# A change to a kernel

A Trainium2 kernel in raw Bass. Each change is traced through the code before it is run; then its result is given, and at the end why.

## The inputs

The reference program's inputs, by name, type and shape:

~~~text
L0_attn_a_X: float32 [8, 256, 128]
L0_attn_a_Wq: float32 [128, 256]
L0_attn_a_Wk: float32 [128, 256]
L0_attn_a_Wv: float32 [128, 256]
L0_attn_a_Wo: float32 [256, 128]
L0_attn_a_lambda_q1: float32 [16, 8]
L0_attn_a_lambda_k1: float32 [16, 8]
L0_attn_a_lambda_q2: float32 [16, 8]
L0_attn_a_lambda_k2: float32 [16, 8]
L0_attn_a_rms_scale: float32 [16]
L0_attn_b_Wq: float32 [128, 128]
L0_attn_b_Wk: float32 [128, 128]
L0_attn_b_Wv: float32 [128, 128]
L0_attn_b_Wo: float32 [128, 128]
L0_ffn_fc1_A: float32 [32, 128, 64]
L0_ffn_fc1_B: float32 [32, 64, 512]
L0_ffn_fc2_A: float32 [32, 512, 64]
L0_ffn_fc2_B: float32 [32, 64, 128]
L0_ffn_fc1_logits: float32 [32]
L0_ffn_fc2_logits: float32 [32]
~~~

## The kernel

This version passes the check below. Parts that the changes do not touch are left out, as marked.

~~~python
from contextlib import ExitStack
import numpy as np
import concourse.bass as bass
from concourse import mybir
F32 = mybir.dt.float32
BF16 = mybir.dt.bfloat16
I32 = mybir.dt.int32
ALU = mybir.AluOpType
ACT = mybir.ActivationFunctionType
AX = mybir.AxisListType.X
P = 128
SEQS, SEQ, D = 8, 256, 128
TILES = SEQS * SEQ // P
FIRST = 1
# ... lines 15 to 20 stand in the diff
PRIMS, R = 32, 64
KR = PRIMS * R // P
LN_EPS = 1e-5
RMS_EPS = 1e-5
LIN_EPS = 1e-12
LAMBDA_INIT = 0.8
SCALE = float(1.0 / np.sqrt(DH))
# ... lines 28 to 37 left out
UMAPS = 4
UNITS = SEQS * MAPS // UMAPS
UPG = GMAPS // UMAPS
UPS = MAPS // UMAPS
SLOTS = 16
# ... lines 43 to 52 stand in the diff
    return not isinstance(value, int) or value > 0
def repeat(eng, turns, turn):
    turn(0)
    with eng.Fori(1, turns) as it:
        turn(it)
def hybrid_kernel(nc, X, Wq, Wk, Wv, Wo, lq1, lk1, lq2, lk2, rms_scale, bWq, bWk, bWv, bWo,
# ... lines 59 to 62 left out
    with ExitStack() as ctx:
        def sb(name, shape, dt=F32):
            return ctx.enter_context(nc.sbuf_tensor(name, shape, dt))
        def sem(name):
            return ctx.enter_context(nc.semaphore(name))
        ps = ctx.enter_context(nc.psum_tensor("ps", [P, 8, 512], F32))
        xs = sb("xs", [P, TILES, D])
        moments = sb("moments", [P, TILES, 2])
        stats = sb("stats", [P, TILES, 6])
# ... lines 72 to 78 stand in the diff
        ident_bf = sb("ident_bf", [P, P], BF16)
        future = sb("future", [P, P])
        future_bf = sb("future_bf", [P, 2, P], BF16)
# ... lines 82 to 112 left out
        def carve(at, shape, dt=F32, parts=P):
            n = int(np.prod(shape))
            words = n if dt == F32 else n // 2
            ap = arena[0:parts, at:at + words]
            if dt != F32:
                ap = ap.bitcast(dt)
            names = "abcdef"[:len(shape)]
            if len(shape) > 1:
                ap = ap.rearrange(f"p ({' '.join(names)}) -> p {' '.join(names)}",
                                  **{k: s for k, s in zip(names[1:], shape[1:])})
            return ap, at + words
        a1, at = carve(0, (PRIMS * R,))
        b1, at = carve(at, (KR, F))
        a2, at = carve(at, (FCH, PRIMS, R))
        b2, at = carve(at, (KR, D))
        stack23, at = carve(0, (2, 2, GMAPS, SEQ), BF16)
        vaug, at = carve(at, (2, TPS, HEADS, DV + 1))
        probs, at = carve(at, (PROBS, BANKS_U, 512))
        ot_sb, at = carve(at, (2, SEQ))
        o_sb, at = carve(at, (2, TPS, MAPS, DV + 1))
        rowmax, at = carve(at, (2, TPS, GMAPS))
        shift, at = carve(at, (2, SHIFT_ROWS, SEQ), BF16, GMAPS)
        rden, at = carve(at, (TPS, MAPS))
        rden2, at = carve(at, (TPS, HEADS))
        o1, at = carve(at, (TPS, HEADS, DV))
        o2, at = carve(at, (TPS, HEADS, DV))
# ... lines 139 to 152 stand in the diff
        def fill_stacks(pool, slot, filled, before):
            pair = float(np.array([0x3F803F80], np.uint32).view(np.float32)[0])
            q, k = (s.rearrange("p m t -> p (m t)").bitcast(F32) for s in (q_stack(slot), k_stack(slot)))
# ... lines 156 to 163 left out
        rms_in = sem("rms_in")
        fc1_a_in, fc2_b_in = sem("fc1_a_in"), sem("fc2_b_in")
        fc1_b_in = [sem(f"fc1_b_in{i}") for i in range(4)]
# ... lines 167 to 175 stand in the diff
        xnT_done = sem("xnT_done")
        proj_done = sem("proj_done")
        high_done = sem("high_done")
# ... lines 179 to 197 left out
        def load_stack(eng, g, slot):
            half = slot % 2
            seq = (g - half) // 2 if isinstance(g, int) else g
# ... lines 201 to 207 left out
        def token_moments(dve, tick, tile, n, stats_sem, aggr_sem, k, first=0, at=0):
# ... lines 209 to 220 left out
            nc.vector.tensor_scalar(moments[:, bass.ds(tile, n), :], moments_new[:, at:at + n, :], 1.0, None,
                                    op0=ALU.mult).then_inc(aggr_sem, 1)
        FGROUPS = 4 + KR
        with nc.Block() as block:
            @block.sync
            def _(sp):
# ... lines 227 to 273 left out
            def _(pool):
                nc.gpsimd.memset(eps[:], LN_EPS).then_inc(eps_done, 1)
# ... lines 276 to 302 left out
                                op=ALU.subtract).then_inc(low_done, 1)
                repeat(pool, SEQS // 2, turn)
# ... lines 305 to 316 stand in the diff
                        act.wait_ge(xT_done, b + 1)
                        nc.scalar.copy(xnT1[:, u, :], ps[:, 4 * u, 0:SEQ]).then_inc(xnT_done, 1)
                    for u in range(2):
                        b = 2 * it + u
                        if past(it):
# ... lines 322 to 339 left out
                nc.scalar.activation(lam_exp[:], lam_sum[:], ACT.Exp).then_inc(s_lame, 1)
# ... lines 341 to 345 left out
                for i in range(5, FGROUPS, 2):
# ... lines 347 to 349 left out
                    nc.scalar.activation(a2T[:, (i - 4) % 4, :], ps[:, i % 2, :], ACT.Copy,
                                         scale=mix_col[:, 1, i - 4:i - 3]).then_inc(fT_done_act, 1)
# ... lines 352 to 354 left out
            def _(dve):
                def first_moments(i):
                    dve.wait_ge(x_in[i], 16)
                    for t in range(4 * i, 4 * i + 4):
                        nc.vector.bn_stats(stats[:, t, :], xs[:, t, :]).then_inc(stats_done, 1)
# ... lines 360 to 369 stand in the diff
                        dve.wait_ge(xT_done, 2 * it)
                    for u in range(2):
                        for t in range(TPS):
                            tile = 2 * (2 * it + u) + t
                            last = nc.vector.tensor_scalar(xn1[:, u, t, :], xs[:, tile, :],
                                                           moments[:, tile, 0:1], rstd[:, bass.ds(tile, 1)],
                                                           op0=ALU.subtract, op1=ALU.mult)
                        last.then_inc(xn_done, 1)
                def split(it, u):
                    b = 2 * it + u
                    for side in range(2):
                        dve.wait_ge(high_done, 2 * b + side + 1)
                        if past(b):
                            dve.wait_ge(low_done, 2 * b)
                        nc.vector.tensor_tensor(
                            qk_rest[:, u, side, :], ps[:, 4 * u + 1 + side, :],
                            qk_parts[:, u, 2 * side:2 * side + 2, :].rearrange("p c t -> p (c t)"),
                            op=ALU.subtract).then_inc(rest_done, 1)
                    for side in range(2):
                        dve.wait_ge(rest_done, 2 * b + side + 1)
                        nc.vector.tensor_copy(
# ... lines 391 to 403 stand in the diff
                    nc.vector.tensor_reduce(out=lg_negmax[:, i:i + 1], in_=logits[:, i, :], axis=AX, op=ALU.max,
                                            negate=True).then_inc(s_lg, 1)
                for i in range(2):
                    nc.vector.tensor_tensor(lam_prod[:, i, :], lam_in[:, 2 * i, :], lam_in[:, 2 * i + 1, :],
                                            op=ALU.mult).then_inc(s_mix, 1)
                for i in range(2):
                    dve.wait_ge(s_mix, i + 1)
                    nc.vector.tensor_reduce(out=lam_sum[:, i, :],
                                            in_=lam_prod[:, i, :].rearrange("p (h d) -> p h d", d=DH),
                                            axis=AX, op=ALU.add).then_inc(s_lam, 1)
                dve.wait_ge(s_lge, 2)
                nc.vector.reciprocal(lg_inv[:], lg_sum[:]).then_inc(s_mix, 1)
                dve.wait_ge(s_mix, 3)
                for i in range(2):
                    nc.vector.tensor_scalar(mix[:, i, :], lg_exp[:, i, :], lg_inv[:, i:i + 1], None,
                                            op0=ALU.mult).then_inc(s_mix, 1)
# ... lines 420 to 428 left out
                dve.wait_ge(rms_in, 16 * P // DV)
                nc.vector.tensor_scalar(wo[:], wo_raw[:], rms_col[:, 0:1], 1.0 - LAMBDA_INIT,
                                        op0=ALU.mult, op1=ALU.mult).then_inc(wo_done, 1)
# ... lines 432 to 437 left out
                for i in [0, 1, 2, 3] + list(range(4, FGROUPS, 2)):
                    dve.wait_ge(fT_ps, i + 1)
                    if i < 4:
                        nc.vector.tensor_tensor(
                            a1T[:, 4 * i:4 * i + 4, :], ps[:, i % 2, :].rearrange("p (c d) -> p c d", c=4),
                            mix_col[:, 0, 4 * i:4 * i + 4].unsqueeze(2).to_broadcast([P, 4, P]),
                            op=ALU.mult).then_inc(fT_done, 1)
# ... lines 445 to 453 left out
            def _(pe):
# ... lines 455 to 549 left out
        o_copied = sem("o_copied")
        rden_done = sem("rden_done")
# ... lines 552 to 558 stand in the diff
        oproj_done = sem("oproj_done")
        resid_done = sem("resid_done")
        st2_done = sem("st2_done")
        mom2_done = sem("mom2_done")
        root = sem("root")
        S_BANK, T_BANK, O_BANK, M_BANK = 0, 3, 5, 7
        TAIL = UPS + 1
        TAIL_OUT = L_OPT - UPS
# ... lines 567 to 579 left out
        def seq(it, j, lag):
            return (SLOTS // UPS) * it + (j - lag) // UPS
        def shifts_before(it, j):
            return (SLOTS // UPG) * it + (j - L_SHIFT - 1) // UPG + 1
        def attend_sync(sp):
# ... lines 585 to 594 left out
            with sp.Fori(0, GROUPS // 4 - 1) as it:
                for k in range(4):
                    g = 4 * it + k
                    store_shift(g + 1, (k + 1) % 4)
                    sp.wait_ge(scoredT, BANKS_U * UPG * (g + 1))
                    load_stack(sp, 2 * (it + 1) + k // 2, k)
            for g in range(GROUPS - 4, GROUPS - 1):
                store_shift(g + 1, (g + 1) % 4)
        def attend_gpsimd(pool, amid):
# ... lines 604 to 610 stand in the diff
                        op=ALU.mult).then_inc(normed, 1)
            for started in (post, normed):
                pool.sem_inc(started, FIRST)
            for slot in (2, 3):
                fill_stacks(pool, slot, filled_23, 3 * (slot - 2))
            def emit(it, j):
                n = unit(it, j, L_EXP)
                if live(n, UNITS):
                    r = (j - L_EXP) % PROBS
                    for s in range(BANKS_U):
                        pool.wait_ge(exp_done, BANKS_U * n + s + 1)
# ... lines 622 to 634 left out
                if (j - L_DEN) % UPS == 0 and live(b, SEQS):
                    v = (j - L_DEN) // UPS % 2
                    num = o_sb[:, v].rearrange("p t (h c) d -> p (t h) c d", c=2)
                    inv = rden.rearrange("p t (h c) -> p (t h) c", c=2)
                    pool.wait_ge(rden_done, b + 1)
                    if past(b):
                        pool.wait_ge(post, FIRST + 4 * b)
                        pool.wait_ge(normed, FIRST + b)
                    nc.gpsimd.tensor_tensor(rden2, rden.rearrange("p t (h c) -> p t h c", c=2)[:, :, :, 1],
                                            lam[:].unsqueeze(1).to_broadcast([P, TPS, HEADS]),
                                            op=ALU.mult).then_inc(post, 1)
                    nc.gpsimd.tensor_tensor(o1.rearrange("p t h d -> p (t h) d"), num[:, :, 0, 0:DV],
                                            inv[:, :, 0:1].to_broadcast([P, TPS * HEADS, DV]),
                                            op=ALU.mult).then_inc(post, 1)
                b = seq(it, j, L_DIFF)
                if (j - L_DIFF) % UPS == 0 and live(b, SEQS):
                    v = (j - L_DIFF) // UPS % 2
                    num = o_sb[:, v].rearrange("p t (h c) d -> p (t h) c d", c=2)
                    pool.wait_ge(post, FIRST + 4 * b + 1)
                    nc.gpsimd.tensor_tensor(
                        o2.rearrange("p t h d -> p (t h) d"), num[:, :, 1, 0:DV],
                        rden2.rearrange("p t h -> p (t h)").unsqueeze(2).to_broadcast([P, TPS * HEADS, DV]),
                        op=ALU.mult).then_inc(post, 1)
                    pool.wait_ge(post, FIRST + 4 * b + 3)
                    nc.gpsimd.tensor_tensor(o1, o1, o2, op=ALU.subtract).then_inc(post, 1)
            turns(pool, emit, amid)
        def attend_scalar(act, amid):
            def emit(it, j):
                n = unit(it, j, L_EXP)
                g = group(it, j, L_SHIFT)
                if live(n, UNITS):
                    r = (j - L_EXP) % PROBS
                    if past(n - PROBS + 1):
                        act.wait_ge(pv_done, n - PROBS + 1)
                    for s in range(BANKS_U):
                        act.wait_ge(scoredT, BANKS_U * n + s + 1)
                        bank = T_BANK + (j - L_EXP + s) % 2
                        nc.scalar.activation(probs[:, r, s, :], ps[:, bank, :], ACT.Exp,
                                             scale=SCALE).then_inc(exp_done, 1)
                        if s == 0 and (j - L_SHIFT) % UPG == 0 and live(g, GROUPS):
# ... lines 675 to 684 stand in the diff
                    act.wait_ge(pv_done, n + 1)
                    if past(n - 1):
# ... lines 687 to 689 left out
                if live(n, UNITS):
                    u, v = (j - L_OT) % UPS, (j - L_OT) // UPS % 2
                    act.wait_ge(ott_done, n + 1)
                    b = seq(it, j, L_OT)
                    if u == 0 and past(b - 1):
                        act.wait_ge(post, FIRST + 4 * (b - 1))
                    src = ps[:, M_BANK, 0:TPS * P].rearrange("p (t m d) -> p t m d", t=TPS, m=UMAPS)
                    nc.scalar.copy(o_sb[:, v, :, UMAPS * u:UMAPS * u + UMAPS, :],
                                   src[:, :, :, 0:DV + 1]).then_inc(o_copied, 1)
                columns(it, j)
                b = seq(it, j, L_VAUG)
                if (j - L_VAUG) % UPS == 0 and live(b, SEQS):
                    if past(b - 1):
                        act.wait_ge(pv_done, UPS * (b - 1))
                    nc.scalar.copy(vaug[:, (j - L_VAUG) // UPS % 2].rearrange("p t h d -> p t (h d)"),
                                   values[:, bass.ds(TPS * b, TPS), :, :].rearrange("p t h d -> p t (h d)"))\
                        .then_inc(vaug_done, 1)
            def squares(it, j):
                b = seq(it, j, L_SQ)
                if (j - L_SQ) % UPS == 0 and live(b, SEQS):
                    act.wait_ge(post, FIRST + 4 * b + 4)
# ... lines 711 to 717 stand in the diff
                    act.wait_ge(nT_done, FIRST + b + 1)
                    nc.scalar.copy(oT.rearrange("p a b c -> p (a b c)"), ps[:, M_BANK, :])\
                        .then_inc(oT_done, 1)
            def shift_high(it, j):
                g, k = group(it, j, L_SHIFT), (j - L_SHIFT) // UPG
                act.wait_ge(maxT_done, g + 1)
                if past(g - 1):
                    act.wait_ge(shift_in[(k - 2) % 4], 32 * (it + (k - 2) // 4 + 1))
                nc.scalar.activation(shift[:, k % 2, 0, :], ps[0:GMAPS, M_BANK, 0:SEQ], ACT.Copy,
                                     scale=-1.0).then_inc(shift_hi, 1)
            turns(act, emit, amid)
        def attend_vector(dve, amid):
            for started in (ms_raw, resid_done, mom2_done, root):
                dve.sem_inc(started, FIRST)
            nc.vector.memset(ps[:, O_BANK:O_BANK + 2, 0:SEQ], 0.0).then_inc(cleared, 1)
            def shift_low(it, j):
                g = group(it, j, L_SHIFT)
                if (j - L_SHIFT) % UPG == 0 and live(g, GROUPS):
                    k = (j - L_SHIFT) // UPG
                    dve.wait_ge(shift_hi, g + 1)
                    nc.vector.scalar_tensor_tensor(
                        out=shift[:, k % 2, 1, :], in0=ps[0:GMAPS, M_BANK, 0:SEQ], scalar=-1.0,
                        in1=shift[:, k % 2, 0, :], op0=ALU.mult, op1=ALU.subtract).then_inc(shift_lo, 1)
            def residual(it, j):
                b = seq(it, j, L_OPROJ)
                if (j - L_OPROJ) % UPS == 0 and live(b, SEQS):
                    dve.wait_ge(oproj_done, b + 1)
                    x2 = xs[:, bass.ds(2 * b, 2), :].rearrange("p t d -> p (t d)")
                    nc.vector.tensor_tensor(x2, ps[:, M_BANK, 0:TPS * D], x2, op=ALU.add)\
                        .then_inc(resid_done, 1)
            def mean_squares(it, j):
                b = seq(it, j, L_MS)
# ... lines 750 to 787 stand in the diff
                    uu, gs = j % UPG, j // UPG % 2
                    for s in range(BANKS_U):
                        bank = S_BANK + s
                        dve.wait_ge(scored, BANKS_U * n + s + 1)
                        if s == 0:
                            carry_wait(dve, tick_dve)
                            for m in range(UMAPS):
                                block = ps[:, bank, m * P:(m + 1) * P]
                                at = UMAPS * uu + m
                                last = nc.vector.tensor_tensor_reduce(
                                    out=block, in0=block, in1=future[:], scale=1.0, scalar=LOWEST, op0=ALU.add,
# ... lines 799 to 805 left out
                        if s == 0:
                            shift_low(it, j)
# ... lines 808 to 820 stand in the diff
                    dve.wait_ge(o_copied, UPS * (b + 1))
# ... lines 822 to 828 stand in the diff
                    token_moments(dve, tick_dve, TPS * b, TPS, st2_done, mom2_done, b, FIRST)
            turns(dve, emit, amid)
        def attend_tensor(pe, amid):
            pe.sem_inc(nT_done, FIRST)
            def score_bank(it, j, s):
# ... lines 834 to 839 left out
                if past(n):
                    pe.wait_ge(maxed, BANKS_U * (n - 1) + s + 1)
# ... lines 842 to 854 left out
            def shifted_bank(it, j, s):
# ... lines 856 to 862 left out
                if past(BANKS_U * n + s - 1):
                    pe.wait_ge(exp_done, BANKS_U * n + s - 1)
# ... lines 865 to 895 left out
            def emit(it, j):
# ... lines 897 to 917 left out
                if live(n, UNITS):
# ... lines 919 to 924 left out
                    if (j - L_OPROJ) % UPS == 0 and live(b, SEQS):
                        pe.wait_ge(resid_done, FIRST + b + 1)
# ... lines 927 to 934 left out
                if (j - L_OPT) % UPS == 0 and live(b, SEQS):
                    pe.wait_ge(normed, FIRST + b + 1)
                    transposes_copied(it, j + 1)
                    if past(b):
                        pe.wait_ge(resid_done, FIRST + b)
# ... lines 940 to 962 left out
        BT = 4
        BLOCKS = TILES // BT
        SPB = BT // TPS
        at = 0
        hT, at = carve(at, (2, FCH, BT * P))
        f_xn, at = carve(at, (2, BT, D))
# ... lines 969 to 985 stand in the diff
        def normed_rows(act, out_tile, tile):
            return nc.scalar.activation(out_tile, xs[:, tile, :], ACT.Identity, bias=shift_ln[:, bass.ds(tile, 1)],
                                        scale=rstd[:, bass.ds(tile, 1)])
        def feed_rows_scalar(act, S, k):
            act.wait_ge(S["ln"], k + 1)
            if k >= 2:
                act.wait_ge(S["xT"], k - 1)
            for t in range(BT):
                last = normed_rows(act, f_xn[:, k % 2, t, :], BT * k + t)
            last.then_inc(S["xn"], 1)
        def feed_columns_scalar(act, S, k):
            act.wait_ge(S["xT"], k + 1)
            if k >= 2:
                act.wait_ge(S["up"], FCH * (k - 1))
            nc.scalar.copy(f_xnT[:, k % 2, :], ps[:, k % 2, :]).then_inc(S["xnT"], 1)
        def feed_gelu_scalar(act, S, k):
            if k >= 2:
                act.wait_ge(S["down"], k - 1)
            for c in range(FCH):
                act.wait_ge(S["up"], FCH * k + c + 1)
                nc.scalar.activation(hT[:, k % 2, c, :], ps[:, 2 + c, :], ACT.Gelu_apprx_tanh)\
                    .then_inc(S["gelu"], 1)
        def feed_residual_vector(dve, S, k):
            x4 = xs[:, BT * k:BT * k + BT, :].rearrange("p t d -> p (t d)")
            dve.wait_ge(S["down"], k + 1)
            nc.vector.tensor_tensor(x4, ps[:, 6 + k % 2, :], x4, op=ALU.add).then_inc(S["res"], 1)
            if S is F1:
                dve.wait_ge(S["res"], k + 1)
                token_moments(dve, tick_dve, BT * k, BT, S["st"], S["mom"], k, at=TPS)
        def feed_transpose_tensor(pe, S, k):
            pe.wait_ge(S["xn"], k + 1)
            if k >= 2:
                pe.wait_ge(S["xnT"], k - 1)
            for t in range(BT):
                last = nc.tensor.transpose(ps[:, k % 2, t * P:(t + 1) * P], f_xn[:, k % 2, t, :], ident[:])
            last.then_inc(S["xT"], 1)
        def feed_up_tensor(pe, S, k):
            pe.wait_ge(S["xnT"], k + 1)
            for c in range(FCH):
                if k > 0:
                    pe.wait_ge(S["gelu"], FCH * (k - 1) + c + 1)
                nc.tensor.matmul(ps[:, 2 + c, :], w1[:, c * P:(c + 1) * P], f_xnT[:, k % 2, :],
                                 start=True, stop=True).then_inc(S["up"], 1)
        def feed_down_tensor(pe, S, k):
            pe.wait_ge(S["gelu"], FCH * (k + 1))
            if k >= 2:
                pe.wait_ge(S["res"], k - 1)
# ... lines 1033 to 1037 left out
            last.then_inc(S["down"], 1)
        def feed_store_sync(sp):
            for k in range(TILES // BT):
                sp.wait_ge(F2["res"], k + 1)
                sp.dma_start(out_tiles[:, BT * k:BT * k + BT, :], xs[:, BT * k:BT * k + BT, :])\
                  .then_inc(F2["stored"], 16)
            sp.wait_ge(F2["stored"], 16 * TILES // BT)
        E1 = DH + 1
        EG = 3
        at = feed_end
        xn, at = carve(at, (2, TPS, D))
        xnT, at = carve(at, (2, TPS * P))
        low, at = carve(at, (2, TPS, 2 * D))
        phi, at = carve(at, (2, TPS, 2 * D))
        vb, at = carve(at, (2, TPS, D))
        kv, at = carve(at, (2, TPS, E1, D))
        prod, at = carve(at, (2, E1, D))
        nd, at = carve(at, (2, TPS, E1, HEADS))
# ... lines 1056 to 1062 stand in the diff
            for m in range(4):
                amid(m)
                emit(m // 2, m % 2)
# ... lines 1066 to 1072 left out
        def linear_gpsimd(pool, amid):
            pool.sem_inc(L["oraw"], FIRST)
            def emit(it, u):
                b, w = 2 * it + u - BACK, (u - BACK) % 2
                if live(b, SEQS):
                    pool.wait_ge(L["inv"], b + 1)
                    if past(b - 1):
                        pool.wait_ge(L["oT"], FIRST + b - 1)
# ... lines 1081 to 1084 left out
                    last.then_inc(L["oraw"], 1)
                    pool.wait_ge(L["oraw"], FIRST + b + 1)
# ... lines 1087 to 1090 left out
                if live(b, SEQS):
                    for t in range(TPS):
                        pool.wait_ge(L["phi"], TPS * b + t + 1)
                        pool.wait_ge(L["v"], TPS * b + t + 1)
                        if past(b - 1):
                            pool.wait_ge(L["pre"], 2 * EG * (b - 1))
                        kh = phi[:, w, t, D:2 * D].rearrange("p (h d) -> p h d", d=DH)
                        vh = vb[:, w, t, :].rearrange("p (h e) -> p e h", e=DH)
                        nc.gpsimd.tensor_tensor(
# ... lines 1100 to 1102 left out
                            .then_inc(L["kv"], 1)
                        nc.gpsimd.tensor_copy(kv[:, w, t, DH, :], phi[:, w, t, D:2 * D])\
                            .then_inc(L["kv"], 1)
            slots(pool, emit, amid)
        def linear_scalar(act, amid):
            def emit(it, u):
# ... lines 1109 to 1117 left out
                if live(b, SEQS):
                    for t in range(TPS):
# ... lines 1120 to 1122 left out
                        nc.scalar.activation(low[:, w, t, :], ps[:, 1 + t, 0:2 * D], ACT.Relu,
                                             scale=-1.0).then_inc(L["neg"], 1)
# ... lines 1125 to 1199 left out
        def linear_tensor(pe, amid):
            pe.sem_inc(L["out"], FIRST)
            pe.sem_inc(L["oT"], FIRST)
# ... lines 1203 to 1216 left out
            def emit(it, u):
                b, w = 2 * it + u - PROJ, (u - PROJ) % 2
                if live(b, SEQS):
                    for t in range(TPS):
                        pe.wait_ge(L["xnT"], b + 1)
                        if past(b):
                            pe.wait_ge(L["phi"], TPS * b)
                            pe.wait_ge(L["v"], TPS * b)
                        nc.tensor.matmul(ps[:, 1 + t, 0:3 * D], xnT[:, w, t * P:(t + 1) * P],
                                         wbT[:, 0:3, :].rearrange("p a b -> p (a b)"),
                                         start=True, stop=True).then_inc(L["qkv"], 1)
# ... lines 1228 to 1230 left out
                if live(b, SEQS):
                    pe.wait_ge(L["xn"], b + 1)
                    if past(b):
                        pe.wait_ge(L["xnT"], b)
                    for t in range(TPS):
                        last = nc.tensor.transpose(ps[:, 0, t * P:(t + 1) * P], xn[:, u, t, :], ident[:])
                    last.then_inc(L["xT"], 1)
                running_sums(it, u, EG)
                b, w = 2 * it + u - BACK, (u - BACK) % 2
                if live(b, SEQS):
                    pe.wait_ge(L["o"], b + 1)
                    if past(b):
                        pe.wait_ge(L["res"], b)
                    for t in range(TPS):
                        last = nc.tensor.transpose(ps[:, 7, t * P:(t + 1) * P], o[:, w, t, :], ident[:])
                    last.then_inc(L["oT"], 1)
                running_sums(it, u, EG + 1)
                running_sums(it, u, EG + 2)
                if live(b, SEQS):
                    pe.wait_ge(L["oTs"], b + 1)
# ... lines 1251 to 1256 left out
        with nc.Block() as block:
            @block.sync
            def _(sp):
# ... lines 1260 to 1262 left out
            def _(pool):
                attend_gpsimd(pool, lambda slot: None)
                linear_gpsimd(pool, lambda slot: None)
            @block.scalar
            def _(act):
# ... lines 1268 to 1274 stand in the diff
                    if slot == TAIL - 1:
                        feed_columns_scalar(act, F1, 0)
                        feed_columns_scalar(act, F1, 1)
                        load_table(act, ACT.Gelu_apprx_tanh)
                    if slot == TAIL + 1:
                        feed_gelu_scalar(act, F1, 0)
                    if slot == TAIL_OUT:
                        feed_rows_scalar(act, F1, 2)
                        feed_gelu_scalar(act, F1, 1)
# ... lines 1284 to 1319 stand in the diff
                        feed_columns_scalar(act, F2, 0)
                        feed_columns_scalar(act, F2, 1)
                    if slot == SEQS + 2:
                        load_table(act, ACT.Gelu_apprx_tanh)
# ... lines 1324 to 1333 stand in the diff
                feed_rows_scalar(act, F2, 3)
                feed_gelu_scalar(act, F2, 2)
                feed_columns_scalar(act, F2, 3)
                feed_gelu_scalar(act, F2, 3)
            @block.vector
            def _(dve):
# ... lines 1340 to 1368 stand in the diff
            def _(pe):
                def amid_attend(slot):
                    if slot == TAIL - 1:
                        pe.wait_ge(maxed, BANKS_U * UNITS)
                        feed_transpose_tensor(pe, F1, 0)
                        feed_transpose_tensor(pe, F1, 1)
                    if slot == TAIL:
                        pe.wait_ge(exp_done, BANKS_U * UNITS)
# ... lines 1377 to 1383 left out
                def amid_linear(slot):
                    if slot == 0:
                        pe.wait_ge(resid_done, FIRST + SEQS)
# ... lines 1387 to 1389 left out
                        pe.wait_ge(F1["xnT"], BLOCKS)
                    if slot == 1:
                        feed_up_tensor(pe, F1, 3)
                        pe.wait_ge(F1["gelu"], FCH * (BLOCKS - 1) + 1)
                    if slot == 2:
                        feed_down_tensor(pe, F1, 3)
                        pe.wait_ge(F1["gelu"], FCH * BLOCKS)
                        pe.wait_ge(F1["res"], BLOCKS - 1)
                    if slot == 3:
                        pe.wait_ge(F1["res"], BLOCKS)
                    if slot == SEQS + 1:
                        pe.wait_ge(L["xnT"], SEQS)
                        pe.wait_ge(L["phi"], TPS * SEQS)
                        feed_transpose_tensor(pe, F2, 0)
                        feed_transpose_tensor(pe, F2, 1)
                    if slot == SEQS + 2:
                        pe.wait_ge(L["prod"], 2 * EG * SEQS)
# ... lines 1407 to 1412 left out
                pe.wait_ge(L["res"], SEQS)
# ... lines 1414 to 1442 left out
~~~

## The check

Each version is built for the chip and then run in the instruction-level simulator with its race detector on. The run must end, and the outputs must be finite and agree with the reference within bounds. A version can fail by a data race, a semaphore race, a deadlock, NaN or inf, wrong values, a read of memory that it has not written, or a refusal by the build. The simulator fills memory that was never written with NaN and refuses most reads of bytes that still belong to an earlier tile.

## Change 1, to the kernel above

~~~diff
--- before.py
+++ after.py
@@ -15,6 +15,7 @@
 TPS = SEQ // P
 HEADS, DH = 16, 8
 DV = 2 * DH
+ROOT_OF_INV_DV = 0.25
 MAPS = 2 * HEADS
 F = 512
 FCH = F // P
@@ -43,10 +44,7 @@
 BANKS_U = 3
 PROBS = 4
 L_SHIFT, L_EXP, L_PV, L_OT, L_VAUG = 4, 6, 8, 9, 5
-L_DEN, L_DIFF, L_SQ, L_MS, L_NORM, L_OPT, L_OPROJ, L_STAT = 16, 17, 19, 19, 22, 22, 23, 23
-ROOT_SEED = 0x5F3759DF
-ROOT_STEPS, ROOT_FIRST = 11, 2
-POINTS = 4
+L_DEN, L_DIFF, L_SQ, L_MS, L_ROOT, L_NORM, L_OPT, L_OPROJ, L_STAT = 16, 17, 19, 19, 20, 21, 21, 22, 22
 def live(index, count):
     return not isinstance(index, int) or 0 <= index < count
 def past(value):
@@ -72,7 +70,7 @@
         shift_ln = sb("shift_ln", [P, TILES])
         moments_new = sb("moments_new", [P, 8, 2])
         rstd = sb("rstd", [P, TILES])
-        std = sb("std", [P, TILES])
+        log_var = sb("log_var", [P, TILES])
         eps = sb("eps", [P, 1])
         junk = sb("junk", [P, 16])
         ident = sb("ident", [P, P])
@@ -139,14 +137,14 @@
         o_n, at = carve(at, (TPS, HEADS, DV))
         msum, at = carve(at, (TPS * HEADS,))
         mrms, at = carve(at, (TPS * HEADS,))
-        root_half, at = carve(at, (TPS * HEADS,))
-        root_tmp, at = carve(at, (TPS * HEADS,))
         oT, at = carve(at, (TPS, 2, P))
         def q_stack(slot):
             return stack01[:, slot, 0] if slot < 2 else stack23[:, slot - 2, 0]
         def k_stack(slot):
             return stack01[:, slot, 1] if slot < 2 else stack23[:, slot - 2, 1]
         junk_columns = iter(range(16))
+        def load_log_exp(act):
+            nc.scalar.preload_act_table_set("natural_log_exp_and_others")
         def load_table(act, function):
             column = next(junk_columns)
             nc.scalar.activation(junk[:, column:column + 1], eps[:], function)
@@ -167,9 +165,9 @@
         fc2_a_in = [sem(f"fc2_a_in{i}") for i in range(4)]
         consts = sem("consts")
         eps_done = sem("eps_done")
+        log_done = sem("log_done")
         stats_done = sem("stats_done")
         moments_done = sem("moments_done")
-        std_done = sem("std_done")
         rstd_done = sem("rstd_done")
         xn_done = sem("xn_done")
         xT_done = sem("xT_done")
@@ -305,12 +303,13 @@
             @block.scalar
             def _(act):
                 act.wait_ge(eps_done, 1)
-                load_table(act, ACT.Sqrt)
+                load_log_exp(act)
                 for i in range(4):
                     c = slice(4 * i, 4 * i + 4)
                     act.wait_ge(moments_done, 4 * i + 4)
-                    nc.scalar.activation(std[:, c], moments[:, c, 1], ACT.Sqrt, bias=eps[:, 0:1]).then_inc(std_done, 1)
-                load_table(act, ACT.Exp)
+                    nc.scalar.activation(log_var[:, c], moments[:, c, 1], ACT.Ln, bias=eps[:, 0:1]).then_inc(log_done, 1)
+                    act.wait_ge(log_done, i + 1)
+                    nc.scalar.activation(rstd[:, c], log_var[:, c], ACT.Exp, scale=-0.5).then_inc(rstd_done, 1)
                 def turn(it):
                     for u in range(2):
                         b = 2 * it + u
@@ -360,10 +359,6 @@
                     dve.wait_ge(stats_done, 4 * i + 4)
                     for t in range(4 * i, 4 * i + 4):
                         nc.vector.bn_aggr(moments[:, t, :], stats[:, t, :]).then_inc(moments_done, 1)
-                def first_rstd(i):
-                    c = slice(4 * i, 4 * i + 4)
-                    dve.wait_ge(std_done, i + 1)
-                    nc.vector.reciprocal(rstd[:, c], std[:, c]).then_inc(rstd_done, 1)
                 def rows(it):
                     dve.wait_ge(rstd_done, it + 1)
                     if past(it):
@@ -391,13 +386,10 @@
                             qk_parts[:, u, 4 + 2 * side:6 + 2 * side, :].rearrange("p c t -> p (c t)"),
                             qk_rest[:, u, side, :]).then_inc(mid_done, 1)
                 first_moments(0)
-                first_rstd(0)
                 rows(0)
                 first_moments(1)
                 first_moments(2)
                 first_moments(3)
-                for i in range(1, 4):
-                    first_rstd(i)
                 split(0, 0)
                 dve.wait_ge(small_in, 16 * 11)
                 for i in range(2):
@@ -552,7 +544,7 @@
         post = sem("post")
         sq_done = sem("sq_done")
         ms_raw = sem("ms_raw")
-        ms_done = sem("ms_done")
+        ms_log = sem("ms_log")
         normed = sem("normed")
         nT_done = sem("nT_done")
         oT_done = sem("oT_done")
@@ -604,7 +596,7 @@
             def normalise(it, j):
                 b = seq(it, j, L_NORM)
                 if (j - L_NORM) % UPS == 0 and live(b, SEQS):
-                    pool.wait_ge(root, FIRST + ROOT_STEPS * (b + 1))
+                    pool.wait_ge(root, FIRST + b + 1)
                     nc.gpsimd.tensor_tensor(
                         o_n.rearrange("p t h d -> p (t h) d"), o1.rearrange("p t h d -> p (t h) d"),
                         mrms.unsqueeze(2).to_broadcast([P, TPS * HEADS, DV]),
@@ -675,10 +667,12 @@
                             shift_high(it, j)
                         if s == 0:
                             squares(it, j)
+                            inverse_root(it, j)
                 if not live(n, UNITS) and (j - L_SHIFT) % UPG == 0 and live(g, GROUPS):
                     shift_high(it, j)
                 if not live(n, UNITS):
                     squares(it, j)
+                    inverse_root(it, j)
                 n = unit(it, j, L_PV)
                 if live(n, UNITS):
                     r = (j - L_PV) % 2
@@ -711,7 +705,17 @@
                     if past(b):
                         act.wait_ge(nT_done, FIRST + b)
                     nc.scalar.activation(o_n.rearrange("p t h d -> p (t h d)"),
-                                         o1.rearrange("p t h d -> p (t h d)"), ACT.Square).then_inc(sq_done, 1)
+                                         o1.rearrange("p t h d -> p (t h d)"), ACT.Square,
+                                         scale=ROOT_OF_INV_DV).then_inc(sq_done, 1)
+            def inverse_root(it, j):
+                b = seq(it, j, L_ROOT)
+                if (j - L_ROOT) % UPS == 0 and live(b, SEQS):
+                    act.wait_ge(ms_raw, FIRST + b + 1)
+                    nc.scalar.activation(msum, msum, ACT.Ln, bias=eps[:, 0:1]).then_inc(ms_log, 1)
+                    act.wait_ge(ms_log, b + 1)
+                    if past(b):
+                        act.wait_ge(normed, FIRST + b)
+                    nc.scalar.activation(mrms, msum, ACT.Exp, scale=-0.5).then_inc(root, 1)
             def columns(it, j):
                 b = seq(it, j, L_OPT)
                 if (j - L_OPT) % UPS == 0 and live(b, SEQS):
@@ -750,38 +754,9 @@
                 if (j - L_MS) % UPS == 0 and live(b, SEQS):
                     dve.wait_ge(sq_done, b + 1)
                     if past(b):
-                        dve.wait_ge(root, FIRST + ROOT_STEPS * b)
+                        dve.wait_ge(root, FIRST + b)
                     nc.vector.tensor_reduce(out=msum, in_=o_n.rearrange("p t h d -> p (t h) d"), axis=AX,
                                             op=ALU.add).then_inc(ms_raw, 1)
-                    dve.wait_ge(ms_raw, FIRST + b + 1)
-                    nc.vector.tensor_scalar(msum, msum, 1.0 / DV, RMS_EPS, op0=ALU.mult,
-                                            op1=ALU.add).then_inc(ms_done, 1)
-            def root_step(it, j, point):
-                for step in range(ROOT_STEPS):
-                    at = 2 + step
-                    lag = L_MS + at // POINTS
-                    b = seq(it, j, lag)
-                    if at % POINTS != point or (j - lag) % UPS or not live(b, SEQS):
-                        continue
-                    dve.wait_ge(root, FIRST + ROOT_STEPS * b + step)
-                    if step == 0:
-                        dve.wait_ge(ms_done, b + 1)
-                        nc.vector.tensor_scalar(root_half, msum, -0.5, None, op0=ALU.mult)
-                        last = nc.vector.tensor_scalar(root_tmp.bitcast(I32), msum.bitcast(I32), 1, None,
-                                                       op0=ALU.logical_shift_right)
-                    elif step == 1:
-                        if past(b):
-                            dve.wait_ge(normed, FIRST + b)
-                        last = nc.vector.tensor_scalar(mrms.bitcast(I32), root_tmp.bitcast(I32), -1.0,
-                                                       float(ROOT_SEED), op0=ALU.mult, op1=ALU.add)
-                    elif (step - ROOT_FIRST) % 3 == 0:
-                        last = nc.vector.tensor_tensor(root_tmp, mrms, mrms, op=ALU.mult)
-                    elif (step - ROOT_FIRST) % 3 == 1:
-                        last = nc.vector.tensor_tensor(root_tmp, root_tmp, root_half, op=ALU.mult)
-                    else:
-                        last = nc.vector.scalar_tensor_tensor(out=mrms, in0=root_tmp, scalar=1.5, in1=mrms,
-                                                              op0=ALU.add, op1=ALU.mult)
-                    last.then_inc(root, 1)
             def emit(it, j):
                 n = unit(it, j, 0)
                 if live(n, UNITS):
@@ -808,13 +783,10 @@
                             residual(it, j)
                         if s == 1:
                             mean_squares(it, j)
-                        root_step(it, j, s)
                 else:
                     shift_low(it, j)
                     residual(it, j)
                     mean_squares(it, j)
-                    for s in range(BANKS_U):
-                        root_step(it, j, s)
                 b = seq(it, j, L_DEN)
                 if (j - L_DEN) % UPS == 0 and live(b, SEQS):
                     v = (j - L_DEN) // UPS % 2
@@ -822,7 +794,6 @@
                     if past(b):
                         dve.wait_ge(post, FIRST + 4 * b)
                     nc.vector.reciprocal(rden, o_sb[:, v, :, :, DV]).then_inc(rden_done, 1)
-                root_step(it, j, POINTS - 1)
                 b = seq(it, j, L_STAT)
                 if (j - L_STAT) % UPS == 0 and live(b, SEQS):
                     dve.wait_ge(resid_done, FIRST + b + 1)
@@ -969,17 +940,20 @@
         f_xnT, at = carve(at, (2, BT * P))
         feed_end = at
         def feed_sems(tag):
-            return {k: sem(f"{tag}_{k}") for k in "std rstd ln xn xT xnT up gelu down res st mom stored".split()}
+            return {k: sem(f"{tag}_{k}") for k in "log rstd ln xn xT xnT up gelu down res st mom stored".split()}
         F1, F2 = feed_sems("f1"), feed_sems("f2")
-        def block_std(act, S, *blocks):
+        def block_log(act, S, *blocks):
             for k in blocks:
                 c = slice(BT * k, BT * k + BT)
-                nc.scalar.activation(std[:, c], moments[:, c, 1], ACT.Sqrt, bias=eps[:, 0:1]).then_inc(S["std"], 1)
-        def block_rstd(dve, S, *blocks):
+                nc.scalar.activation(log_var[:, c], moments[:, c, 1], ACT.Ln, bias=eps[:, 0:1]).then_inc(S["log"], 1)
+        def block_rstd(act, S, *blocks):
             for k in blocks:
                 c = slice(BT * k, BT * k + BT)
-                dve.wait_ge(S["std"], k + 1)
-                nc.vector.reciprocal(rstd[:, c], std[:, c]).then_inc(S["rstd"], 1)
+                act.wait_ge(S["log"], k + 1)
+                nc.scalar.activation(rstd[:, c], log_var[:, c], ACT.Exp, scale=-0.5).then_inc(S["rstd"], 1)
+        def block_shift(dve, S, *blocks):
+            for k in blocks:
+                c = slice(BT * k, BT * k + BT)
                 dve.wait_ge(S["rstd"], k + 1)
                 nc.vector.scalar_tensor_tensor(out=shift_ln[:, c], in0=moments[:, c, 0], scalar=-1.0,
                                                in1=rstd[:, c], op0=ALU.mult, op1=ALU.mult).then_inc(S["ln"], 1)
@@ -1056,7 +1030,7 @@
         inv, at = carve(at, (2, TPS, HEADS))
         o, at = carve(at, (2, TPS, D))
         oT_l, at = carve(at, (2, TPS * P))
-        names = ("std rstd ln xn xT xnT qkv neg exp phi v kv pre prod nd inv oraw o oT oTs out res st mom").split()
+        names = ("log rstd ln xn xT xnT qkv neg exp phi v kv pre prod nd inv oraw o oT oTs out res st mom").split()
         L = {k: sem(f"l_{k}") for k in names}
         PROJ, SUM, BACK = 1, 2, 3
         def slots(eng, emit, amid):
@@ -1268,7 +1242,8 @@
                 def amid_attend(slot):
                     if slot == TAIL - 3:
                         act.wait_ge(mom2_done, FIRST + 2 * SPB * 3)
-                        block_std(act, F1, 0, 1, 2)
+                        block_log(act, F1, 0, 1, 2)
+                        block_rstd(act, F1, 0, 1, 2)
                     if slot == TAIL - 2:
                         feed_rows_scalar(act, F1, 0)
                         feed_rows_scalar(act, F1, 1)
@@ -1284,36 +1259,37 @@
                         feed_columns_scalar(act, F1, 2)
                     if slot == TAIL_OUT + 1:
                         feed_gelu_scalar(act, F1, 2)
-                        load_table(act, ACT.Sqrt)
+                        load_log_exp(act)
                 def amid_linear(slot):
                     if slot == 0:
                         act.wait_ge(mom2_done, FIRST + 2 * SEQS)
-                        block_std(act, F1, 3)
+                        block_log(act, F1, 3)
+                        block_rstd(act, F1, 3)
                         act.wait_ge(F1["mom"], 2)
-                        act.wait_ge(F1["rstd"], 2)
-                        block_std(act, L, 0)
+                        block_log(act, L, 0)
+                        block_rstd(act, L, 0)
                         feed_rows_scalar(act, F1, 3)
                         feed_columns_scalar(act, F1, 3)
                         act.wait_ge(L["ln"], 1)
                     if slot == 1:
                         act.wait_ge(F1["mom"], 2 * 2)
-                        block_std(act, L, 1)
+                        block_log(act, L, 1)
+                        block_rstd(act, L, 1)
                         load_table(act, ACT.Gelu_apprx_tanh)
                         feed_gelu_scalar(act, F1, 3)
-                        load_table(act, ACT.Exp)
+                        load_log_exp(act)
                     if slot == 2:
                         act.wait_ge(L["ln"], 2)
                     if slot == 3:
                         act.wait_ge(F1["mom"], 2 * BLOCKS)
-                        act.wait_ge(F1["rstd"], BLOCKS)
-                        block_std(act, L, 2, 3)
-                        load_table(act, ACT.Exp)
+                        block_log(act, L, 2, 3)
+                        block_rstd(act, L, 2, 3)
                     if slot == 4:
                         act.wait_ge(L["ln"], BLOCKS)
                     if slot == SEQS:
                         act.wait_ge(L["mom"], 2 * SPB * 2)
-                        act.wait_ge(L["rstd"], 2)
-                        block_std(act, F2, 0, 1)
+                        block_log(act, F2, 0, 1)
+                        block_rstd(act, F2, 0, 1)
                     if slot == SEQS + 1:
                         feed_rows_scalar(act, F2, 0)
                         feed_rows_scalar(act, F2, 1)
@@ -1324,10 +1300,10 @@
                         feed_gelu_scalar(act, F2, 0)
                 attend_scalar(act, amid_attend)
                 linear_scalar(act, amid_linear)
-                load_table(act, ACT.Sqrt)
+                load_log_exp(act)
                 act.wait_ge(L["mom"], 2 * SEQS)
-                act.wait_ge(L["rstd"], BLOCKS)
-                block_std(act, F2, 2, 3)
+                block_log(act, F2, 2, 3)
+                block_rstd(act, F2, 2, 3)
                 feed_rows_scalar(act, F2, 2)
                 feed_gelu_scalar(act, F2, 1)
                 feed_columns_scalar(act, F2, 2)
@@ -1340,29 +1316,29 @@
                 def amid_attend(slot):
                     if slot == TAIL - 2:
                         dve.wait_ge(scoredT, BANKS_U * UNITS)
-                        block_rstd(dve, F1, 0, 1, 2)
+                        block_shift(dve, F1, 0, 1, 2)
                     if slot == TAIL_OUT + 1:
                         feed_residual_vector(dve, F1, 0)
                 def amid_linear(slot):
                     if slot == 0:
-                        block_rstd(dve, F1, 3)
+                        block_shift(dve, F1, 3)
                         dve.wait_ge(F1["xn"], 2)
-                        block_rstd(dve, L, 0)
+                        block_shift(dve, L, 0)
                         feed_residual_vector(dve, F1, 1)
-                        block_rstd(dve, L, 1)
+                        block_shift(dve, L, 1)
                         feed_residual_vector(dve, F1, 2)
                     if slot == 2:
                         feed_residual_vector(dve, F1, 3)
                     if slot == 3:
                         dve.wait_ge(F1["xn"], BLOCKS)
-                        block_rstd(dve, L, 2, 3)
+                        block_shift(dve, L, 2, 3)
                     if slot == SEQS:
                         dve.wait_ge(L["xn"], SPB * 2)
-                        block_rstd(dve, F2, 0, 1)
+                        block_shift(dve, F2, 0, 1)
                 attend_vector(dve, amid_attend)
                 linear_vector(dve, amid_linear)
                 dve.wait_ge(L["xn"], SEQS)
-                block_rstd(dve, F2, 2, 3)
+                block_shift(dve, F2, 2, 3)
                 for k in range(BLOCKS):
                     feed_residual_vector(dve, F2, k)
             @block.tensor
~~~

### Trace

1. Hunks in order.
   - Constants: `ROOT_OF_INV_DV` added; ROOT_*/POINTS dropped; `L_ROOT` = 20, NORM/OPT 22→21, OPROJ/STAT 23→22.
   - `std` becomes `log_var`, same shape. Arena: `root_half` and `root_tmp` dropped, `oT` moves down.
   - `load_log_exp` added; `log_done` replaces `std_done`.
   - Startup: ACT computes `rstd` by Ln then Exp; DVE `first_rstd` removed.
   - `ms_log` replaces `ms_done`; the pool's `root` wait counts one per sequence.
   - ACT gains `inverse_root` on `msum`, `mrms`; Square is scaled.
   - DVE loses the scaling of `msum` and all `root_step` calls.
   - Feed and linear: `block_log`, `block_rstd` on ACT, `block_shift` on DVE; ACT waits on `rstd` semaphores removed.

2. Arithmetic. DV = 2*8 = 16 and 0.25² = 1/16, so the Square writes x²/DV and the reduction gives the mean. `Ln(msum + eps)` then `Exp(-0.5 * ...)` is the inverse root. `eps` holds `LN_EPS` = 1e-5, which equals `RMS_EPS`. The variance path is the same with `moments[:, c, 1]`. The values agree.

3. Operands. `bias=eps[:, 0:1]` is a [P,1] SBUF pointer and scale -0.5 an immediate. `msum`, `mrms`, `log_var` and `rstd` are fp32 SBUF. `eps` is written by the pool and ACT waits `eps_done` first. `preload_act_table_set("natural_log_exp_and_others")` names a set which the Trainium skill's ScalarE page lists as holding both exp and ln. The builder method itself is not printed.

4. Startup order. DVE issues `first_moments(0)`, raising `moments_done` to 4; ACT waits 4, runs Ln, waits `log_done` 1, runs Exp, raises `rstd_done` to 1. DVE `rows(0)` waits `rstd_done` 1. ACT block 1 needs `moments_done` 8, which DVE gives after `rows(0)`. For the last, i = 3: 16 moments, `log_done` 4, `rstd_done` 4. No cycle. ACT reads its own Ln result only after a wait, which covers the Vector page's warning about same-engine read-after-write.

5. Does `root` break, since DVE starts it and ACT now increments it? DVE does `sem_inc` of `ms_raw`, `resid_done`, `mom2_done`, `root`, all 1, before any reduction. For b = 0, ACT waits `ms_raw` ≥ 2, which needs DVE's later reduction, so DVE's start of `root` precedes ACT's increment. The pool then waits `root` ≥ 2; only 1+1 reaches it. For b = 3 it waits 5, for b = 7 it waits 9. Could ACT run ahead and fill a count? Its increment for b+1 needs `ms_raw` FIRST+b+2, again after DVE. Two engines feed the count, but in a fixed order; what remains is whether the detector dislikes a second incrementing engine.

6. `msum` and `mrms`. DVE's reduction for b ≥ 1 waits `root` FIRST+b, so the Exp of b-1 has finished reading `msum`. The in-place Ln waits `ms_raw`; the Exp waits `ms_log` b+1. The Exp writes `mrms` only after `normed` FIRST+b, when the pool has read the previous value. The pool overwrites `o_n` after `root`, which follows Ln, which follows the reduction that read `o_n`. Closed.

7. Deadlock in the rotation. Take b = 0: Square at j = 19, reduction at j = 19 in DVE bank s = 1, `inverse_root` at j = 20, normalise and transposes at 21, projection, residual and statistics at 22. At j = 20 ACT first does its exp bank 0 and `shift_high`, then waits on DVE's slot 19. DVE's slot 19 needs `sq_done` from ACT's slot 19, already issued. DVE's slot 20 `shift_low` needs `shift_hi`, issued before `inverse_root`. NORM and OPT still share a slot, as do OPROJ and STAT, with one slot between the pairs. The same spacing holds for b = 7: 75, 76, 77, 78.

8. PSUM bank 7 with the shifted lags. Transposes now fall at j mod 8 = 5 and projection at 6. The printed PE line `transposes_copied(it, j + 1)` precedes the transposes, `resid_done` FIRST+b guards them for b ≥ 1, and the wait `resid_done` FIRST+b+1 is keyed by `L_OPROJ`, so it moves too. Shift transposes are tied to j mod 4 = 0, with `shift_low` at slot 4 before 5. The definition of `transposes_copied` and the waits for shifts are left out, so this closes only as far as the printed, lag-keyed lines go.

9. Tail. `TAIL_OUT` = 21-8 = 13. With j = 64+slot, the last transposes are at 77, slot 13, and the last projection at slot 14 = `TAIL_OUT + 1`; the correspondence is kept. The `mom2_done` wait of 1+2*2*3 = 13 needs sequences 0 to 5; sequence 5 finishes at 62. The last `inverse_root`, slot 12, falls after the Gelu table load at slot 8. Does it evaluate in the wrong set? The ScalarE page states that the back end puts a load before each activation that needs one, so this costs time, not values.

10. `rstd` and `log_var` rewritten by ACT in later phases. F1 blocks 0 to 2 are written in the second nc.Block, after the first block's `rows`. L block 0 is written after `F1["mom"]` ≥ 2, which follows residual 0, its matmuls, and so F1's rows of block 0; those followed `F1["ln"]`, so the DVE read of `rstd` is over as well. L 1 waits 4; L 2 and 3 wait 8. F2 0 and 1 wait `L["mom"]` ≥ 8, four sequences, whose residuals come after their `L["xn"]`; F2 2 and 3 wait 16. Each removed `rstd` wait guarded DVE's reciprocal reading `std`; its replacement read is ACT's own Exp, completed by those chains.

11. `shift_ln` is still written by DVE, behind `F1["xn"]` 2, `F1["xn"]` 4, `L["xn"]` 4 and `L["xn"]` 8. `block_shift` waits `rstd` k+1 before reading. `moments` for F1 block 0 is overwritten only after `down`, hence after ACT's Ln.

12. Cycle in linear slots 0 and 1: ACT writes F1 3 and L 0, then rows of F1 3 need `ln` 4, given by DVE's first call. DVE next needs `F1["xn"]` 2, long met, and `L["rstd"]` 1, issued before. DVE's `block_shift(L, 1)` needs ACT's slot 1, which needs `F1["mom"]` 4, raised by DVE's preceding residual. ACT's slot 2 wait `L["ln"]` 2 follows. No loop.

13. Weighing: no certain fault. The riskiest new access is `mrms` and `root` under `inverse_root`, closed by `act.wait_ge(ms_raw, FIRST + b + 1)` and `act.wait_ge(normed, FIRST + b)`. Remaining doubts are the mixed incrementers of `root`, a semaphore race if anything, and the hidden bank-7 lines. The forecast is a pass.

Verdict before the run: it passes the check (chance of passing: 75 in 100).

### Result

The version passed the check.

## Why change 1 passed

A near version was refused by the build:

~~~text
AssertionError: tensor_scalar on nc.gpsimd: op0=pow and op1=bypass must each be one of bypass, add, subtract, mult, max, min, is_equal, is_gt, is_ge, is_le, is_lt, the Pool engine's TENSOR_SCALAR op set (neuron-cc: NCC_IXCG966 "Instruction engine check failed (Pool)"; a bit-vector op pair is a Vector-engine-only form there, NCC_IBIR766). not_equal and the bit-vector ops run on nc.vector.tensor_scalar; divide, pow, mod and abs_max on neither engine's tensor_scalar
  line 1383, in kernel: hybrid_kernel(nc, *args)
  line 343, in hybrid_kernel: @block.vector
  line 383, in _: first_rstd(0)
[cut]
~~~

From that version to this one (the hunks that bear on the fault; 13 others are left out):

~~~diff
--- before.py
+++ after.py
@@ -300,5 +304,11 @@
             def _(act):
                 act.wait_ge(eps_done, 1)
-                load_table(act, ACT.Exp)
+                load_log_exp(act)
+                for i in range(4):
+                    c = slice(4 * i, 4 * i + 4)
+                    act.wait_ge(moments_done, 4 * i + 4)
+                    nc.scalar.activation(log_var[:, c], moments[:, c, 1], ACT.Ln, bias=eps[:, 0:1]).then_inc(log_done, 1)
+                    act.wait_ge(log_done, i + 1)
+                    nc.scalar.activation(rstd[:, c], log_var[:, c], ACT.Exp, scale=-0.5).then_inc(rstd_done, 1)
                 def turn(it):
                     for u in range(2):
@@ -350,8 +360,4 @@
                     for t in range(4 * i, 4 * i + 4):
                         nc.vector.bn_aggr(moments[:, t, :], stats[:, t, :]).then_inc(moments_done, 1)
-                def first_rstd(i):
-                    c = slice(4 * i, 4 * i + 4)
-                    dve.wait_ge(moments_done, 4 * i + 4)
-                    nc.gpsimd.tensor_scalar(rstd[:, c], moments[:, c, 1], -0.5, None, op0=ALU.pow).then_inc(rstd_done, 1)
                 def rows(it):
                     dve.wait_ge(rstd_done, it + 1)
@@ -381,11 +387,8 @@
                             qk_rest[:, u, side, :]).then_inc(mid_done, 1)
                 first_moments(0)
-                first_rstd(0)
                 rows(0)
                 first_moments(1)
                 first_moments(2)
                 first_moments(3)
-                for i in range(1, 4):
-                    first_rstd(i)
                 split(0, 0)
                 dve.wait_ge(small_in, 16 * 11)
@@ -702,4 +708,13 @@
                                          o1.rearrange("p t h d -> p (t h d)"), ACT.Square,
                                          scale=ROOT_OF_INV_DV).then_inc(sq_done, 1)
+            def inverse_root(it, j):
+                b = seq(it, j, L_ROOT)
+                if (j - L_ROOT) % UPS == 0 and live(b, SEQS):
+                    act.wait_ge(ms_raw, FIRST + b + 1)
+                    nc.scalar.activation(msum, msum, ACT.Ln, bias=eps[:, 0:1]).then_inc(ms_log, 1)
+                    act.wait_ge(ms_log, b + 1)
+                    if past(b):
+                        act.wait_ge(normed, FIRST + b)
+                    nc.scalar.activation(mrms, msum, ACT.Exp, scale=-0.5).then_inc(root, 1)
             def columns(it, j):
                 b = seq(it, j, L_OPT)
@@ -743,11 +758,4 @@
                     nc.vector.tensor_reduce(out=msum, in_=o_n.rearrange("p t h d -> p (t h) d"), axis=AX,
                                             op=ALU.add).then_inc(ms_raw, 1)
-            def inverse_root(it, j):
-                b = seq(it, j, L_MS)
-                if (j - L_MS) % UPS == 0 and live(b, SEQS):
-                    dve.wait_ge(ms_raw, FIRST + b + 1)
-                    if past(b):
-                        dve.wait_ge(normed, FIRST + b)
-                    nc.gpsimd.tensor_scalar(mrms, msum, -0.5, None, op0=ALU.pow).then_inc(root, 1)
             def emit(it, j):
                 n = unit(it, j, 0)
@@ -936,10 +941,18 @@
         feed_end = at
         def feed_sems(tag):
-            return {k: sem(f"{tag}_{k}") for k in "rstd ln xn xT xnT up gelu down res st mom stored".split()}
+            return {k: sem(f"{tag}_{k}") for k in "log rstd ln xn xT xnT up gelu down res st mom stored".split()}
         F1, F2 = feed_sems("f1"), feed_sems("f2")
-        def block_rstd(dve, S, *blocks):
+        def block_log(act, S, *blocks):
             for k in blocks:
                 c = slice(BT * k, BT * k + BT)
-                nc.gpsimd.tensor_scalar(rstd[:, c], moments[:, c, 1], -0.5, None, op0=ALU.pow).then_inc(S["rstd"], 1)
+                nc.scalar.activation(log_var[:, c], moments[:, c, 1], ACT.Ln, bias=eps[:, 0:1]).then_inc(S["log"], 1)
+        def block_rstd(act, S, *blocks):
+            for k in blocks:
+                c = slice(BT * k, BT * k + BT)
+                act.wait_ge(S["log"], k + 1)
+                nc.scalar.activation(rstd[:, c], log_var[:, c], ACT.Exp, scale=-0.5).then_inc(S["rstd"], 1)
+        def block_shift(dve, S, *blocks):
+            for k in blocks:
+                c = slice(BT * k, BT * k + BT)
                 dve.wait_ge(S["rstd"], k + 1)
                 nc.vector.scalar_tensor_tensor(out=shift_ln[:, c], in0=moments[:, c, 0], scalar=-1.0,
~~~

The change needs x^(-0.5) for three things: the startup `rstd`, the per-block `rstd` and the RMS `mrms`. The easiest place to break is the engine and function chosen for that power.

This version issues each one on ScalarE as two activations. The RMS case uses `nc.scalar.activation(msum, msum, ACT.Ln, bias=eps[:, 0:1])` and then `nc.scalar.activation(mrms, msum, ACT.Exp, scale=-0.5)`, with `act.wait_ge(ms_log, b + 1)` between them. The ScalarE page lists exp and ln together in `natural_log_exp_and_others`.

The near version wrote `nc.gpsimd.tensor_scalar(rstd[:, c], moments[:, c, 1], -0.5, None, op0=ALU.pow)` in `first_rstd`. The build refused `op0=pow` and named `first_rstd(0)` in the traceback. The deciding rule comes from the message: Pool's TENSOR_SCALAR set has no pow, and pow runs on neither engine's `tensor_scalar`. Moving the line to `nc.vector` would therefore not have helped.

The near version's `block_rstd` and `inverse_root` carry the same `op0=ALU.pow`. The build stopped before reaching them, so their own refusal is not run.

The move also makes ACT a consumer of DVE's reduction. `act.wait_ge(ms_raw, FIRST + b + 1)` orders that read, and `act.wait_ge(normed, FIRST + b)` protects the previous `mrms`. What their absence would cause is not run.

On a chip. No chip run of this version is shown, and a pass in the simulator leaves that open.

The trace in hindsight. The forecast was right. Steps 2 and 3 decided it: the Ln and Exp pair gives the inverse root with operands that ScalarE takes. Step 6 ordered the new `msum` and `mrms` accesses.

Recounted: 0.25² = 1/16, `TAIL_OUT` = 13, the `mom2_done` wait = 13, and the last `inverse_root` at 76, slot 12.

The result settles, for this check, step 3's unseen `preload_act_table_set`, step 5's doubt over two engines raising `root`, and step 8's bank 7. Step 8 rested on left-out `transposes_copied` and an unprinted `GMAPS`, step 9 on the left-out slot mapping, and step 10 partly on the unprinted linear-phase readers of `rstd`.

To carry over. When a change moves an inverse square root to another engine, check that the instruction on that engine accepts the operation: here `pow` was refused on `tensor_scalar`, while Ln then Exp on ScalarE built. Then check that the new engine waits for the producer of its input and for the last reader of its output.
